# A change to a kernel

A Trainium2 kernel in Tile for eight cores. Each change is traced through the code before it is run; then its result is given, and at the end why.

## The inputs

From the reference program:

~~~python
kernel_name = 'mk_prb_d1_jaxref_r8_fe87ec'
~~~

The reference program's inputs, by name, type and shape, before any split over the cores:

~~~text
L0_attn_x: bfloat16 [32, 256, 128]
L0_attn_Wq: bfloat16 [128, 128]
L0_attn_Wk: bfloat16 [128, 128]
L0_attn_Wv: bfloat16 [128, 128]
L0_attn_Wo: bfloat16 [128, 128]
L0_attn_last_k_init: bfloat16 [63, 16, 8]
L0_attn_last_v_init: bfloat16 [63, 16, 8]
L0_ffn_gate_w: bfloat16 [32, 128]
L0_ffn_gate_bias: bfloat16 [32]
L0_ffn_w_gate: bfloat16 [32, 64, 128]
L0_ffn_w_up: bfloat16 [32, 64, 128]
L0_ffn_w_down: bfloat16 [32, 128, 64]
L0_ffn_sh_gate: bfloat16 [128, 128]
L0_ffn_sh_up: bfloat16 [128, 128]
L0_ffn_sh_down: bfloat16 [128, 128]
~~~

## The kernel

This version passes the check below. Lines that stand in the diff are not repeated here, as marked.

~~~python
import concourse.bass as bass
import concourse.tile as tile
from concourse import mybir
BF = mybir.dt.bfloat16
F32 = mybir.dt.float32
ALU = mybir.AluOpType
ACTF = mybir.ActivationFunctionType
AX = mybir.AxisListType
def input_shard_spec():
    return {"L0_attn_x": (("core_a", "core_b", "hbm"), None, None)}
def kernel(tc, ins, outs):
    nc = tc.nc
    x = ins["L0_attn_x"]
    out = outs[0]
    with tc.sbuf_pool(name="const", bufs=1) as cp, tc.sbuf_pool(name="big", bufs=1) as bp, \
# ... lines 16 to 22 stand in the diff
        gw = cp.tile([32, 128], BF, name="gw")
        wg = bp.tile([128, 17, 128], BF, name="wg")
        wu = bp.tile([128, 17, 128], BF, name="wu")
        wgT = bp.tile([128, 2176], BF, name="wgT")
        wuT = bp.tile([128, 2176], BF, name="wuT")
        wdT = bp.tile([128, 2176], BF, name="wdT")
        wd = bp.tile([128, 2176], BF, name="wd")
        kini = cp.tile([64, 128], BF, name="kini")
        vini = cp.tile([64, 128], BF, name="vini")
        nc.vector.memset(kini[:], 0.0)
        nc.vector.memset(vini[:], 0.0)
        gb = cp.tile([128, 32], BF, name="gb")
# ... lines 35 to 45 stand in the diff
        nc.sync.dma_start(out=vini[1:64, :], in_=ins["L0_attn_last_v_init"].rearrange("w h d -> w (h d)"))
        nc.sync.dma_start(out=wu[:, 16], in_=ins["L0_ffn_sh_up"][:, :])
        nc.sync.dma_start(out=wd[:, 0:2048].rearrange("h (e i) -> h e i", e=32), in_=ins["L0_ffn_w_down"].rearrange("e h i -> h e i"))
        nc.sync.dma_start(out=wd[:, 2048:2176], in_=ins["L0_ffn_sh_down"][:, :])
        def wchunk(w, k):
            return w[:, 128 * k:128 * k + 128]
        def dchunk(k):
# ... lines 53 to 100 stand in the diff
        kT = bp.tile([128, 4, 320], BF, name="kT")
        qT = bp.tile([128, 1024], BF, name="qT")
        qbd = bp.tile([128, 4, 1024], BF, name="qbd")
        V4 = bp.tile([128, 16, 544], BF, name="V4")
        V4d = V4[:].rearrange("p b (h x) -> p b h x", x=136)[:, :, :, 0:128].rearrange("p b h (j y) -> p b h j y", y=32)[:, :, :, :, 0:8]
        OT = bp.tile([128, 4, 128, 2], BF, name="OT")
        wT4 = bp.tile([128, 4, 128], BF, name="wT4")
        gwT = cp.tile([128, 32], BF, name="gwT")
# ... lines 109 to 172 stand in the diff
            nc.tensor.matmul(g_ps[:], wchunk(wgT, k), xTf[:, 512 * c:512 * c + 512], start=True, stop=True)
# ... lines 174 to 243 stand in the diff
            hx = wk.tile([16, 2], F32, name="hx")
# ... lines 245 to 250 stand in the diff
            nc.vector.tensor_reduce(out=b1[:], in_=t2[0:1, 0:16], axis=AX.X, op=ALU.max)
# ... lines 252 to 276 stand in the diff
                lo = 256 * s + 64 * (b - 1)
                if b == 0:
                    nc.tensor.matmul(mm[64:128, 0:128], xTf[:, 256 * s:256 * s + 64], wT4[:, 2], start=True, stop=True)
                else:
                    nc.tensor.matmul(mm[:, 128 * b:128 * b + 128], xTf[:, lo:lo + 128], wT4[:, 2], start=True, stop=True)
# ... lines 282 to 323 stand in the diff
            nc.vector.tensor_scalar_max(dn[:], o_ps[:, 256:320], 2.0 ** -120)
            rd = wk.tile([128, 64], BF, name="rd", bufs=2)
            with nc.allow_low_precision("softmax weights are bf16"):
# ... lines 327 to 381 stand in the diff
                cc.remote_dma_broadcast_einops(allr[:, c], res[:, 4 * c:4 * c + 4].rearrange("p n d -> p (n d)"), remote_sem=cc.sems[c], repeat="R p f -> S p R f")
            for c in range(2):
                cc.wait_inc(cc.sems[c], 16, acquire=[allr[:, c]])
                for r in range(8):
                    eng = nc.sync if r % 2 == 0 else nc.scalar
                    eng.dma_start(out=ov[:, r, 2 * c:2 * c + 2], in_=allr[:, c, r].rearrange("p (s two d) -> p s two d", s=2, two=2))
~~~

## The check

Each version is built for the chip and then run in the instruction-level simulator with its race detector on. The run must end, and the outputs must be finite and agree with the reference within bounds. A version can fail by a data race, a semaphore race, a deadlock, NaN or inf, wrong values, a read of memory that it has not written, or a refusal by the build. The simulator fills memory that was never written with NaN and refuses most reads of bytes that still belong to an earlier tile. Tile gives a tile its slot at its first write; tiles of one tag take their slots in the order in which the code first writes them, while other ready work may be reordered; a deadlock over slots is found when the kernel is built.

## Change 1, to the kernel above

~~~diff
--- before.py
+++ after.py
@@ -16,7 +16,7 @@
             tc.sbuf_pool(name="work", bufs=1) as wk, tc.psum_pool(name="ps", bufs=1) as pp:
         def bank(tag, bufs, name=None, dt=F32):
             return pp.tile([128, 512 if dt == F32 else 1024], dt, name=name or tag, tag=tag, bufs=bufs)
-        G = lambda dt=F32: bank("g", 3, dt=dt)
+        G = lambda dt=F32: bank("g", 4, dt=dt)
         x_sb = bp.tile([128, 4, 2, 128], BF, name="x_sb")
         xv = x.rearrange("s (p two) d -> p s two d", two=2)
         w4 = bp.tile([128, 4, 128], BF, name="w4")
@@ -35,11 +35,11 @@
         rows = lambda nme: ins[nme].rearrange("e i h -> (e i) h").rearrange("(p k) h -> p k h", k=16)
         nc.sync.dma_start(out=x_sb[:, 0:2], in_=xv[:, 0:2])
         nc.scalar.dma_start(out=x_sb[:, 2:4], in_=xv[:, 2:4])
+        for i, nme in enumerate(("L0_attn_Wq", "L0_attn_Wk", "L0_attn_Wv", "L0_attn_Wo")):
+            nc.sync.dma_start(out=w4[:, i], in_=ins[nme][:, :])
         nc.sync.dma_start(out=gw[:], in_=ins["L0_ffn_gate_w"][:, :])
         nc.sync.dma_start(out=wg[:, 0:16], in_=rows("L0_ffn_w_gate"))
-        for i, nme in enumerate(("L0_attn_Wq", "L0_attn_Wk", "L0_attn_Wv", "L0_attn_Wo")):
-            nc.sync.dma_start(out=w4[:, i], in_=ins[nme][:, :])
-        nc.scalar.dma_start(out=kini[1:64, :], in_=ins["L0_attn_last_k_init"].rearrange("w h d -> w (h d)"))
+        nc.sync.dma_start(out=kini[1:64, :], in_=ins["L0_attn_last_k_init"].rearrange("w h d -> w (h d)"))
         nc.sync.dma_start(out=gb[:], in_=ins["L0_ffn_gate_bias"][:].partition_broadcast(128))
         nc.sync.dma_start(out=wg[:, 16], in_=ins["L0_ffn_sh_gate"][:, :])
         nc.sync.dma_start(out=wu[:, 0:16], in_=rows("L0_ffn_w_up"))
@@ -53,48 +53,15 @@
             return wd[:, k:2048:16] if k < 16 else wd[:, 2048:2176]
         ones = cp.tile([128, 128], F32, name="ones")
         nc.gpsimd.memset(ones[:], 1.0)
+        identf = cp.tile([128, 128], F32, name="identf")
+        nc.gpsimd.affine_select(out=identf[:], in_=ones[:], pattern=[[-1, 128]], compare_op=ALU.is_equal, fill=0.0, base=0, channel_multiplier=1)
         mhalf = cp.tile([128, 8], F32, name="mhalf")
         nc.gpsimd.memset(mhalf[:], -0.5)
-        identf = cp.tile([128, 128], F32, name="identf")
-        nc.gpsimd.affine_select(out=identf[:], in_=ones[:], pattern=[[-1, 128]], compare_op=ALU.is_equal, fill=0.0, base=0, channel_multiplier=1)
         ident = cp.tile([128, 128], BF, name="ident")
         nc.vector.tensor_copy(ident[:], identf[:])
-        hm = cp.tile([128, 4], F32, name="hm")
-        nc.vector.tensor_reduce(out=hm[:], in_=identf[:].rearrange("p (j h d) -> p h j d", j=4, h=4), axis=AX.XY, op=ALU.add)
-        nc.vector.tensor_scalar_mul(hm[:], hm[:], 8.0 ** -0.5)
-        rep4 = cp.tile([32, 32, 4], BF, name="rep4")
-        nc.vector.tensor_copy(rep4[:], ident[0:32, 0:32].unsqueeze(2).to_broadcast([32, 32, 4]))
-        osel = cp.tile([128, 4, 4, 32], BF, name="osel")
-        nc.gpsimd.affine_select(out=osel[:], in_=ones[:, 0:32].unsqueeze(1).unsqueeze(1).to_broadcast([128, 4, 4, 32]), pattern=[[-8, 4], [-1, 4], [1, 32]], compare_op=ALU.is_equal, fill=0.0, base=0, channel_multiplier=0)
-        irow = cp.tile([128, 16, 8], BF, name="irow")
-        nc.gpsimd.memset(irow[:], 0.0)
-        nc.gpsimd.memset(irow[:, :, 4:8], 1.0)
-        icol = cp.tile([128, 512], BF, name="icol")
-        nc.gpsimd.memset(icol[:], 0.0)
-        nc.gpsimd.memset(icol[0:1, 256:320], 1.0)
-        bd16 = cp.tile([128, 16], BF, name="bd16")
-        m8 = cp.tile([128, 8], F32, name="m8")
-        esel = cp.tile([128, 4, 16, 8], BF, name="esel")
-        with nc.allow_low_precision("exact 0/1 sums"):
-            nc.vector.tensor_reduce(out=bd16[:], in_=identf[:].rearrange("p (g d) -> p g d", d=8), axis=AX.X, op=ALU.add)
-        nc.vector.tensor_reduce(out=m8[:], in_=identf[:].rearrange("p (g d) -> p d g", d=8), axis=AX.X, op=ALU.add)
-        for b in range(4):
-            nc.vector.tensor_scalar_mul(esel[:, b], bd16[:].unsqueeze(2).to_broadcast([128, 16, 8]), m8[:, b:b + 1])
-        zer = cp.tile([128, 128], F32, name="zer")
-        nc.gpsimd.memset(zer[:], 0.0)
-        bm0 = cp.tile([128, 64], F32, name="bm0")
-        bandn = cp.tile([128, 64], BF, name="bandn")
-        nc.gpsimd.affine_select(out=bm0[:], in_=zer[:, 0:64], pattern=[[-1, 64]], compare_op=ALU.is_ge, fill=-1e30, base=-1, channel_multiplier=1)
-        nc.gpsimd.affine_select(out=bandn[:], in_=bm0[:], pattern=[[1, 64]], compare_op=ALU.is_ge, fill=-1e30, base=64, channel_multiplier=-1)
-        am0 = cp.tile([128, 128], F32, name="am0")
-        amask = cp.tile([128, 128], BF, name="amask")
-        for hf in range(2):
-            ps = slice(64 * hf, 64 * hf + 64)
-            nc.gpsimd.affine_select(out=am0[ps], in_=zer[ps], pattern=[[1, 128]], compare_op=ALU.is_ge, fill=-1e30, base=-1, channel_multiplier=-1)
-            nc.gpsimd.affine_select(out=amask[ps], in_=am0[ps], pattern=[[-1, 128]], compare_op=ALU.is_ge, fill=-1e30, base=64, channel_multiplier=1)
-        band2 = cp.tile([128, 2, 64], BF, name="band2")
-        one_r = cp.tile([1, 128], BF, name="one_r")
-        nc.vector.memset(one_r[:], 1.0)
+        warm = cp.tile([1, 8], F32, name="warm")
+        nc.vector.memset(warm[:], 0.0)
+        nc.scalar.activation(out=warm[:], in_=warm[:], func=ACTF.Silu)
         xT = bp.tile([128, 4, 128, 2], BF, name="xT")
         xTl = bp.tile([128, 4, 128, 2], BF, name="xTl")
         xTf = xT[:].rearrange("h s p two -> h (s p two)")
@@ -109,64 +76,91 @@
         cbc = bp.tile([128, 1024], BF, name="cbc")
         negm = bp.tile([128, 4, 2, 128], BF, name="negm")
         negmT = bp.tile([128, 4, 2, 128], BF, name="negmT")
-        nc.vector.memset(negm[:, 0], 0.0)
+        pe_order = tc.manual_schedule(engines={mybir.EngineType.PE})
+        pe_order.__enter__()
+        def wtrans(dst, chunk, k0, k1, copy, t):
+            for k in range(k0, k1):
+                nc.tensor.transpose(t[:, 128 * (k - k0):128 * (k - k0) + 128], chunk(k), ident[:])
+            copy(dst[:, 128 * k0:128 * k1], t[:, 0:128 * (k1 - k0)])
+        act_copy = lambda o, i: nc.scalar.copy(out=o, in_=i)
+        dve_copy = lambda o, i: nc.vector.tensor_copy(o, i)
         st = wk.tile([128, 8, 6], F32, name="st")
         mv = wk.tile([128, 8, 2], F32, name="mv")
         xn8 = x_sb[:].rearrange("p s two d -> p (s two) d")
         xf = wk.tile([128, 8, 128], F32, name="xf")
         rstd = wk.tile([128, 8], F32, name="rstd")
         nbias = wk.tile([128, 8], F32, name="nbias")
-        tp = G(BF)
+        with tc.high_priority():
+            for half in range(2):
+                sl = slice(4 * half, 4 * half + 4)
+                for n in range(4 * half, 4 * half + 4):
+                    nc.vector.bn_stats(out=st[:, n], in_=xn8[:, n])
+                for n in range(4 * half, 4 * half + 4):
+                    nc.vector.bn_aggr(out=mv[:, n], in_=st[:, n])
+                nc.vector.tensor_scalar_add(mv[:, sl, 1], mv[:, sl, 1], 1e-5)
+                nc.gpsimd.tensor_tensor(out=rstd[:, sl], in0=mv[:, sl, 1], in1=mhalf[:, 0:4], op=ALU.pow)
+                nc.vector.scalar_tensor_tensor(out=nbias[:, sl], in0=mv[:, sl, 0], scalar=-1.0, in1=rstd[:, sl], op0=ALU.mult, op1=ALU.mult)
+        tp = bank("u", 2, dt=BF)
         for i in range(4):
             nc.tensor.transpose(tp[:, 128 * i:128 * i + 128], w4[:, i], ident[:])
         nc.tensor.transpose(tp[:, 512:544], gw[:], ident[0:32, 0:32])
-        nc.tensor.transpose(tp[:, 576:640], kini[:], ident[0:64, 0:64])
         nc.scalar.copy(out=wT4[:].rearrange("p a b -> p (a b)"), in_=tp[:, 0:512])
         nc.scalar.copy(out=gwT[:], in_=tp[:, 512:544])
-        nc.scalar.copy(out=kT[:, :, 0:64], in_=tp[:, 576:640].unsqueeze(1).to_broadcast([128, 4, 64]))
-        def wtrans(dst, chunk, k0, k1, copy, tag):
-            t = G(BF) if tag == "g" else bank("u", 2, dt=BF)
-            for k in range(k0, k1):
-                nc.tensor.transpose(t[:, 128 * (k - k0):128 * (k - k0) + 128], chunk(k), ident[:])
-            copy(dst[:, 128 * k0:128 * k1], t[:, 0:128 * (k1 - k0)])
-        act_copy = lambda o, i: nc.scalar.copy(out=o, in_=i)
-        dve_copy = lambda o, i: nc.vector.tensor_copy(o, i)
+        wtrans(wgT, lambda k: wg[:, k], 0, 8, dve_copy, bank("u", 2, dt=BF))
         for half in range(2):
-            sl = slice(4 * half, 4 * half + 4)
-            for n in range(4 * half, 4 * half + 4):
-                nc.vector.bn_stats(out=st[:, n], in_=xn8[:, n])
-                nc.vector.bn_aggr(out=mv[:, n], in_=st[:, n])
-            nc.vector.tensor_scalar_add(mv[:, sl, 1], mv[:, sl, 1], 1e-5)
-            nc.gpsimd.tensor_tensor(out=rstd[:, sl], in0=mv[:, sl, 1], in1=mhalf[:, 0:4], op=ALU.pow)
-            nc.vector.scalar_tensor_tensor(out=nbias[:, sl], in0=mv[:, sl, 0], scalar=-1.0, in1=rstd[:, sl], op0=ALU.mult, op1=ALU.mult)
             xps = G()
-            for n in range(4 * half, 4 * half + 4):
-                if n % 2:
-                    nc.vector.tensor_scalar(out=xf[:, n], in0=xn8[:, n], scalar1=rstd[:, n:n + 1], scalar2=nbias[:, n:n + 1], op0=ALU.mult, op1=ALU.add)
-                else:
-                    nc.scalar.activation(out=xf[:, n], in_=xn8[:, n], func=ACTF.Identity, scale=rstd[:, n:n + 1], bias=nbias[:, n:n + 1])
-                nc.tensor.transpose(xps[:, 128 * (n % 4):128 * (n % 4) + 128], xf[:, n], identf[:])
-            src = xps[:].rearrange("h (s two p) -> h s p two", s=2, two=2)
-            nc.scalar.copy(out=xT[:, 2 * half:2 * half + 2], in_=src)
-            nc.vector.tensor_tensor(out=xTl[:, 2 * half:2 * half + 2], in0=src, in1=xT[:, 2 * half:2 * half + 2], op=ALU.subtract)
-        wtrans(wgT, lambda k: wg[:, k], 0, 8, act_copy, "u")
+            with tc.high_priority():
+                for n in range(4 * half, 4 * half + 4):
+                    if n % 2:
+                        nc.vector.tensor_scalar(out=xf[:, n], in0=xn8[:, n], scalar1=rstd[:, n:n + 1], scalar2=nbias[:, n:n + 1], op0=ALU.mult, op1=ALU.add)
+                    else:
+                        nc.scalar.activation(out=xf[:, n], in_=xn8[:, n], func=ACTF.Identity, scale=rstd[:, n:n + 1], bias=nbias[:, n:n + 1])
+                    nc.tensor.transpose(xps[:, 128 * (n % 4):128 * (n % 4) + 128], xf[:, n], identf[:])
+                src = xps[:].rearrange("h (s two p) -> h s p two", s=2, two=2)
+                nc.scalar.copy(out=xT[:, 2 * half:2 * half + 2], in_=src)
+                nc.vector.tensor_tensor(out=xTl[:, 2 * half:2 * half + 2], in0=src, in1=xT[:, 2 * half:2 * half + 2], op=ALU.subtract)
+        hm = cp.tile([128, 4], F32, name="hm")
+        nc.vector.tensor_reduce(out=hm[:], in_=identf[:].rearrange("p (j h d) -> p h j d", j=4, h=4), axis=AX.XY, op=ALU.add)
+        nc.vector.tensor_scalar_mul(hm[:], hm[:], 8.0 ** -0.5)
+        rep4 = cp.tile([32, 32, 4], BF, name="rep4")
+        nc.vector.tensor_copy(rep4[:], ident[0:32, 0:32].unsqueeze(2).to_broadcast([32, 32, 4]))
+        nc.vector.memset(negm[:, 0], 0.0)
+        zer = cp.tile([128, 128], F32, name="zer")
+        nc.gpsimd.memset(zer[:], 0.0)
+        am0 = cp.tile([128, 128], F32, name="am0")
+        amask = cp.tile([128, 128], BF, name="amask")
+        for hf in range(2):
+            ps = slice(64 * hf, 64 * hf + 64)
+            nc.gpsimd.affine_select(out=am0[ps], in_=zer[ps], pattern=[[1, 128]], compare_op=ALU.is_ge, fill=-1e30, base=-1, channel_multiplier=-1)
+            nc.gpsimd.affine_select(out=amask[ps], in_=am0[ps], pattern=[[-1, 128]], compare_op=ALU.is_ge, fill=-1e30, base=64, channel_multiplier=1)
+        bm0 = cp.tile([128, 64], F32, name="bm0")
+        bandn = cp.tile([128, 64], BF, name="bandn")
+        nc.gpsimd.affine_select(out=bm0[:], in_=zer[:, 0:64], pattern=[[-1, 64]], compare_op=ALU.is_ge, fill=-1e30, base=-1, channel_multiplier=1)
+        nc.gpsimd.affine_select(out=bandn[:], in_=bm0[:], pattern=[[1, 64]], compare_op=ALU.is_ge, fill=-1e30, base=64, channel_multiplier=-1)
+        osel = cp.tile([128, 4, 4, 32], BF, name="osel")
+        nc.gpsimd.affine_select(out=osel[:], in_=ones[:, 0:32].unsqueeze(1).unsqueeze(1).to_broadcast([128, 4, 4, 32]), pattern=[[-8, 4], [-1, 4], [1, 32]], compare_op=ALU.is_equal, fill=0.0, base=0, channel_multiplier=0)
+        irow = cp.tile([128, 16, 8], BF, name="irow")
+        nc.gpsimd.memset(irow[:], 0.0)
+        nc.gpsimd.memset(irow[:, :, 4:8], 1.0)
+        icol = cp.tile([128, 64], BF, name="icol")
+        nc.gpsimd.memset(icol[:], 0.0)
+        nc.gpsimd.memset(icol[0:1, :], 1.0)
         for q in range(4):
             nc.gpsimd.memset(V4[:, 4 * q:4 * q + 4].bitcast(F32), 0.0)
-        lg = bank("u", 2)
-        for n in range(8):
-            s, two = n // 2, n % 2
-            nc.tensor.matmul(lg[:, 32 * n:32 * n + 32], xT[:, s, :, two], gwT[:], start=True, stop=False)
-            nc.tensor.matmul(lg[:, 32 * n:32 * n + 32], xTl[:, s, :, two], gwT[:], start=False, stop=True)
-        sg = wk.tile([128, 8, 32], F32, name="sg")
-        nc.scalar.activation(out=sg[:].rearrange("p n e -> p (n e)"), in_=lg[:, 0:256], func=ACTF.Tanh, scale=0.5)
-        for half in range(2):
+        nc.gpsimd.tensor_copy(V4d[0:64, 0:16:4], vini[:].rearrange("p (j h d) -> p h j d", j=4, h=4).unsqueeze(1).to_broadcast([64, 4, 4, 4, 8]))
+        bd16 = cp.tile([128, 16], BF, name="bd16")
+        m8 = cp.tile([128, 8], F32, name="m8")
+        esel = cp.tile([128, 4, 16, 8], BF, name="esel")
+        band2 = cp.tile([128, 2, 64], BF, name="band2")
+        one_r = cp.tile([1, 128], BF, name="one_r")
+        def qk(i, half):
             cs = slice(512 * half, 512 * half + 512)
             mm = G()
-            nc.tensor.matmul(mm[:], wT4[:, 0], xTf[:, cs], start=True, stop=True)
-            nc.scalar.copy(out=qT[:, cs], in_=mm[:])
-            mm = G()
-            nc.tensor.matmul(mm[:], wT4[:, 1], xTf[:, cs], start=True, stop=True)
-            nc.scalar.copy(out=kT[:, 2 * half:2 * half + 2, 64:320], in_=mm[:].rearrange("p (s t) -> p s t", s=2))
+            nc.tensor.matmul(mm[:], wT4[:, i], xTf[:, cs], start=True, stop=True)
+            if i == 0:
+                nc.scalar.copy(out=qT[:, cs], in_=mm[:])
+            else:
+                nc.scalar.copy(out=kT[:, 2 * half:2 * half + 2, 64:320], in_=mm[:].rearrange("p (s t) -> p s t", s=2))
         sls = {}
         def gate(c, k):
             g_ps = G()
@@ -174,70 +168,92 @@
             sl = wk.tile([128, 512], BF, name="sl", bufs=34)
             nc.scalar.activation(out=sl[:], in_=g_ps[:], func=ACTF.Silu)
             sls[c, k] = sl
-        for k in range(8):
-            gate(0, k)
-        wtrans(wgT, lambda k: wg[:, k], 8, 16, act_copy, "u")
-        wtrans(wgT, lambda k: wg[:, k], 16, 17, act_copy, "u")
-        nc.vector.tensor_scalar(out=sg[:], in0=sg[:], scalar1=0.5, scalar2=0.5, op0=ALU.mult, op1=ALU.add)
-        sc = wk.tile([128, 8, 32], F32, name="sc")
-        nc.vector.tensor_tensor(out=sc[:], in0=sg[:], in1=gb[:].unsqueeze(1).to_broadcast([128, 8, 32]), op=ALU.add)
-        s5 = sc[:].rearrange("p n (g a b) -> p (n g) a b", g=8, a=2)
-        pmx = wk.tile([128, 64, 2], F32, name="pmx")
-        psm = wk.tile([128, 64, 2], F32, name="psm")
-        nc.vector.tensor_tensor(out=pmx[:], in0=s5[:, :, :, 0], in1=s5[:, :, :, 1], op=ALU.max)
-        nc.vector.tensor_tensor(out=psm[:], in0=s5[:, :, :, 0], in1=s5[:, :, :, 1], op=ALU.add)
-        gs = wk.tile([128, 64], F32, name="gs")
-        gs2 = wk.tile([128, 64], F32, name="gs2")
-        nc.vector.tensor_tensor(out=gs[:], in0=pmx[:, :, 0], in1=pmx[:, :, 1], op=ALU.add)
-        nc.vector.tensor_tensor(out=gs2[:], in0=psm[:, :, 0], in1=psm[:, :, 1], op=ALU.max)
-        nc.vector.tensor_tensor(out=gs[:], in0=gs[:], in1=gs2[:], op=ALU.max)
-        g8 = wk.tile([128, 8, 8], F32, name="g8")
-        gr = wk.tile([128, 8, 8], F32, name="gr")
-        for n in range(8):
-            nc.vector.max(out=g8[:, n], in_=gs[:, 8 * n:8 * n + 8])
-        nc.vector.memset(g8[:, :, 4:8], 3e38)
-        for n in range(8):
-            nc.vector.match_replace(out=gr[:, n], in_to_replace=g8[:, n], in_values=gs[:, 8 * n:8 * n + 8], imm_value=-3e38)
-        gm = wk.tile([128, 64], F32, name="gm")
-        nc.vector.tensor_scalar(out=gm[:], in0=gr[:].rearrange("p a b -> p (a b)"), scalar1=-3e38, scalar2=None, op0=ALU.is_equal)
-        mk = wk.tile([128, 8, 32], F32, name="mk")
-        nc.vector.tensor_tensor(out=mk[:].rearrange("p n (g a) -> p (n g) a", a=4), in0=sc[:].rearrange("p n (g a) -> p (n g) a", a=4), in1=gm[:].unsqueeze(2).to_broadcast([128, 64, 4]), op=ALU.mult)
-        t8 = wk.tile([128, 8, 8], F32, name="t8")
-        mr = wk.tile([128, 8, 32], F32, name="mr")
-        for n in range(8):
-            nc.vector.max(out=t8[:, n], in_=mk[:, n])
-        for n in range(8):
-            nc.vector.match_replace(out=mr[:, n], in_to_replace=t8[:, n], in_values=mk[:, n], imm_value=-3e38)
-        wv = wk.tile([128, 8, 32], F32, name="wv")
-        nc.vector.scalar_tensor_tensor(out=wv[:], in0=mr[:], scalar=-3e38, in1=sg[:], op0=ALU.is_equal, op1=ALU.mult)
-        ws = wk.tile([128, 8], F32, name="ws")
-        nc.vector.tensor_reduce(out=ws[:], in_=wv[:], axis=AX.X, op=ALU.add)
-        nc.vector.tensor_scalar_add(ws[:], ws[:], 1e-20)
-        nc.vector.reciprocal(ws[:], ws[:])
-        cb = wk.tile([128, 8, 32], BF, name="cb")
-        nc.vector.scalar_tensor_tensor(out=cb[:], in0=wv[:], scalar=2.5, in1=ws[:].unsqueeze(2).to_broadcast([128, 8, 32]), op0=ALU.mult, op1=ALU.mult)
-        tpc = bank("u", 2, dt=BF)
-        for n in range(8):
-            nc.tensor.transpose(tpc[0:32, 128 * n:128 * n + 128], cb[:, n], ident[:])
-        cT = wk.tile([32, 1024], BF, name="cT")
-        nc.scalar.copy(out=cT[:].rearrange("e (s p two) -> e s p two", s=4, two=2), in_=tpc[0:32].rearrange("e (s two p) -> e s p two", s=4, two=2))
-        for half in range(2):
-            mm = bank("u", 2)
-            nc.tensor.matmul(mm[:], rep4[:].rearrange("e a b -> e (a b)"), cT[:, 512 * half:512 * half + 512], start=True, stop=True)
-            nc.scalar.copy(out=cbc[:, 512 * half:512 * half + 512], in_=mm[:])
+        qk(0, 0)
+        qk(0, 1)
+        qk(1, 0)
+        qk(1, 1)
         for h in range(4):
             nc.vector.tensor_scalar_mul(qbd[:, h, :], qT[:], hm[:, h:h + 1])
+        tk = bank("u", 2, dt=BF)
+        nc.tensor.transpose(tk[:, 0:64], kini[:], ident[0:64, 0:64])
+        nc.scalar.copy(out=kT[:, :, 0:64], in_=tk[:, 0:64].unsqueeze(1).to_broadcast([128, 4, 64]))
+        with nc.allow_low_precision("exact 0/1 sums"):
+            nc.vector.tensor_reduce(out=bd16[:], in_=identf[:].rearrange("p (g d) -> p g d", d=8), axis=AX.X, op=ALU.add)
+        sq = wk.tile([128, 2, 1024], BF, name="sq")
+        nc.vector.tensor_tensor(out=sq[:, 0], in0=qT[:], in1=qT[:], op=ALU.mult)
+        nc.vector.tensor_tensor(out=sq[:, 1].rearrange("p (s t) -> p s t", s=4), in0=kT[:, :, 64:320], in1=kT[:, :, 64:320], op=ALU.mult)
+        nc.vector.memset(one_r[:], 1.0)
+        sg = wk.tile([128, 8, 32], F32, name="sg")
+        def logits():
+            lg = bank("u", 2)
+            for n in range(8):
+                s, two = n // 2, n % 2
+                nc.tensor.matmul(lg[:, 32 * n:32 * n + 32], xT[:, s, :, two], gwT[:], start=True, stop=False)
+                nc.tensor.matmul(lg[:, 32 * n:32 * n + 32], xTl[:, s, :, two], gwT[:], start=False, stop=True)
+            nc.scalar.activation(out=sg[:].rearrange("p n e -> p (n e)"), in_=lg[:, 0:256], func=ACTF.Tanh, scale=0.5)
+            yield
+        def route1():
+            nc.gpsimd.tensor_scalar(out=sg[:], in0=sg[:], scalar1=0.5, scalar2=0.5, op0=ALU.mult, op1=ALU.add)
+            sc = wk.tile([128, 8, 32], F32, name="sc")
+            nc.gpsimd.tensor_tensor(out=sc[:], in0=sg[:], in1=gb[:].unsqueeze(1).to_broadcast([128, 8, 32]), op=ALU.add)
+            s5 = sc[:].rearrange("p n (g a b) -> p (n g) a b", g=8, a=2)
+            pmx = wk.tile([128, 64, 2], F32, name="pmx")
+            psm = wk.tile([128, 64, 2], F32, name="psm")
+            nc.vector.tensor_tensor(out=pmx[:], in0=s5[:, :, :, 0], in1=s5[:, :, :, 1], op=ALU.max)
+            nc.gpsimd.tensor_tensor(out=psm[:], in0=s5[:, :, :, 0], in1=s5[:, :, :, 1], op=ALU.add)
+            gs = wk.tile([128, 64], F32, name="gs")
+            gs2 = wk.tile([128, 64], F32, name="gs2")
+            nc.gpsimd.tensor_tensor(out=gs[:], in0=pmx[:, :, 0], in1=pmx[:, :, 1], op=ALU.add)
+            nc.vector.tensor_tensor(out=gs2[:], in0=psm[:, :, 0], in1=psm[:, :, 1], op=ALU.max)
+            nc.vector.tensor_tensor(out=gs[:], in0=gs[:], in1=gs2[:], op=ALU.max)
+            g8 = wk.tile([128, 8, 8], F32, name="g8")
+            gr = wk.tile([128, 8, 8], F32, name="gr")
+            for n in range(8):
+                nc.vector.max(out=g8[:, n], in_=gs[:, 8 * n:8 * n + 8])
+            nc.vector.memset(g8[:, :, 4:8], 3e38)
+            for n in range(8):
+                nc.vector.match_replace(out=gr[:, n], in_to_replace=g8[:, n], in_values=gs[:, 8 * n:8 * n + 8], imm_value=-3e38)
+            gm = wk.tile([128, 64], F32, name="gm")
+            nc.vector.tensor_scalar(out=gm[:], in0=gr[:].rearrange("p a b -> p (a b)"), scalar1=-3e38, scalar2=None, op0=ALU.is_equal)
+            mk = wk.tile([128, 8, 32], F32, name="mk")
+            nc.vector.tensor_tensor(out=mk[:].rearrange("p n (g a) -> p (n g) a", a=4), in0=sc[:].rearrange("p n (g a) -> p (n g) a", a=4), in1=gm[:].unsqueeze(2).to_broadcast([128, 64, 4]), op=ALU.mult)
+            t8 = wk.tile([128, 8, 8], F32, name="t8")
+            mr = wk.tile([128, 8, 32], F32, name="mr")
+            for n in range(8):
+                nc.vector.max(out=t8[:, n], in_=mk[:, n])
+            for n in range(8):
+                nc.vector.match_replace(out=mr[:, n], in_to_replace=t8[:, n], in_values=mk[:, n], imm_value=-3e38)
+            wv = wk.tile([128, 8, 32], F32, name="wv")
+            nc.vector.scalar_tensor_tensor(out=wv[:], in0=mr[:], scalar=-3e38, in1=sg[:], op0=ALU.is_equal, op1=ALU.mult)
+            ws = wk.tile([128, 8], F32, name="ws")
+            nc.vector.tensor_reduce(out=ws[:], in_=wv[:], axis=AX.X, op=ALU.add)
+            nc.vector.tensor_scalar_add(ws[:], ws[:], 1e-20)
+            nc.vector.reciprocal(ws[:], ws[:])
+            cb = wk.tile([128, 8, 32], BF, name="cb")
+            nc.vector.scalar_tensor_tensor(out=cb[:], in0=wv[:], scalar=2.5, in1=ws[:].unsqueeze(2).to_broadcast([128, 8, 32]), op0=ALU.mult, op1=ALU.mult)
+            route.append(cb)
+        route = []
+        def route2():
+            cb = route[0]
+            tpc = bank("u", 2, dt=BF)
+            for n in range(8):
+                nc.tensor.transpose(tpc[0:32, 128 * n:128 * n + 128], cb[:, n], ident[:])
+            cT = wk.tile([32, 1024], BF, name="cT")
+            nc.scalar.copy(out=cT[:].rearrange("e (s p two) -> e s p two", s=4, two=2), in_=tpc[0:32].rearrange("e (s two p) -> e s p two", s=4, two=2))
+            yield
+            for half in range(2):
+                mm = bank("u", 2)
+                nc.tensor.matmul(mm[:], rep4[:].rearrange("e a b -> e (a b)"), cT[:, 512 * half:512 * half + 512], start=True, stop=True)
+                nc.scalar.copy(out=cbc[:, 512 * half:512 * half + 512], in_=mm[:])
+            yield
         def shift():
-            sq = wk.tile([128, 2, 1024], BF, name="sq")
-            nc.gpsimd.tensor_tensor(out=sq[:, 0], in0=qT[:], in1=qT[:], op=ALU.mult)
-            kv = kT[:, :, 64:320]
-            nc.gpsimd.tensor_tensor(out=sq[:, 1].rearrange("p (s t) -> p s t", s=4), in0=kv, in1=kv, op=ALU.mult)
             bn = bank("u", 2)
             for i in range(2):
                 for n in range(8):
                     nc.tensor.matmul(bn[:, 128 * i + 16 * n:128 * i + 16 * n + 16], sq[:, i, 128 * n:128 * n + 128], bd16[:], start=True, stop=True)
             nm = wk.tile([128, 2, 16], BF, name="nm")
             nc.vector.tensor_reduce(out=nm[:], in_=bn[:, 0:256].rearrange("p (i n g) -> p i g n", i=2, n=8), axis=AX.X, op=ALU.max)
+            yield
             t = bank("u", 2, dt=BF)
             for i in range(2):
                 nc.tensor.transpose(t[0:16, 128 * i:128 * i + 128], nm[:, i], ident[:])
@@ -245,6 +261,7 @@
             nc.vector.tensor_reduce(out=hx[:], in_=t[0:16, 0:256].rearrange("p (i n) -> p i n", i=2), axis=AX.X, op=ALU.max)
             hp = wk.tile([16, 1], BF, name="hp")
             nc.vector.tensor_tensor(out=hp[:], in0=hx[:, 0:1], in1=hx[:, 1:2], op=ALU.mult)
+            yield
             t2 = bank("u", 2, dt=BF)
             nc.tensor.transpose(t2[0:1, 0:16], hp[:], ident[0:16, 0:16])
             b1 = wk.tile([1, 1], F32, name="b1")
@@ -252,25 +269,33 @@
             nc.vector.tensor_scalar(out=b1[:], in0=b1[:], scalar1=-1.05 / 1280.0, scalar2=40.0, op0=ALU.mult, op1=ALU.add)
             nb = wk.tile([1, 1], BF, name="nb")
             nc.vector.tensor_scalar_min(nb[:], b1[:], 0.0)
+            yield
             t3 = bank("u", 2)
             nc.tensor.matmul(t3[:, 0:1], one_r[:], nb[:], start=True, stop=True)
             ncol = wk.tile([128, 1], F32, name="ncol")
             nc.vector.tensor_copy(ncol[:], t3[:, 0:1])
             nc.vector.tensor_copy(band2[:, 1], bandn[:])
             nc.vector.tensor_scalar(out=band2[:, 0], in0=bandn[:], scalar1=ncol[:, 0:1], scalar2=None, op0=ALU.add)
+            yield
         def maxpath(b, sp):
-            for j in range(4):
-                m_ps = G()
-                nc.tensor.matmul(m_ps[:], ident[:], amask[:].unsqueeze(1).to_broadcast([128, 4, 128]), start=True, stop=False, skip_group_check=True)
-                js = slice(32 * j, 32 * j + 32)
+            for jp in range(2):
+                ms = {}
+                for j in (2 * jp, 2 * jp + 1):
+                    ms[j] = bank("u", 2)
+                    nc.tensor.matmul(ms[j][:], ident[:], amask[:].unsqueeze(1).to_broadcast([128, 4, 128]), start=True, stop=False, skip_group_check=True)
                 for h in range(4):
                     for hf in range(2):
-                        s = 2 * sp + hf
-                        nc.tensor.matmul(m_ps[64 * hf:64 * hf + 64, 128 * h:128 * h + 128], qbd[js, h, 256 * s + 64 * b:256 * s + 64 * b + 64], kT[js, s, 64 * b:64 * b + 128], start=False, stop=True, skip_group_check=True)
-                nc.vector.tensor_reduce(out=negm[:, b, sp, 4 * j:4 * j + 4], in_=m_ps[:].rearrange("p (h r) -> p h r", h=4), axis=AX.X, op=ALU.max, negate=True)
+                        for j in ms:
+                            js = slice(32 * j, 32 * j + 32)
+                            s = 2 * sp + hf
+                            nc.tensor.matmul(ms[j][64 * hf:64 * hf + 64, 128 * h:128 * h + 128], qbd[js, h, 256 * s + 64 * b:256 * s + 64 * b + 64], kT[js, s, 64 * b:64 * b + 128], start=False, stop=True, skip_group_check=True)
+                for j in ms:
+                    nc.vector.tensor_reduce(out=negm[:, b, sp, 4 * j:4 * j + 4], in_=ms[j][:].rearrange("p (h r) -> p h r", h=4), axis=AX.X, op=ALU.max, negate=True)
+                yield
             t = bank("u", 2, dt=BF)
             nc.tensor.transpose(t[:, 0:128], negm[:, b, sp], ident[:])
             nc.vector.tensor_copy(negmT[:, b, sp], t[:, 0:128])
+            yield
         def vseq(s):
             mm = bank("u", 2)
             for b in range(4):
@@ -282,42 +307,54 @@
             m4 = mm[:].rearrange("p (b j h d) -> p b h j d", b=4, j=4, h=4)
             nc.scalar.copy(out=V4d[64:128, 4 * s], in_=m4[64:128, 0])
             nc.scalar.copy(out=V4d[:, 4 * s + 1:4 * s + 4], in_=m4[:, 1:4])
+            yield
+        def wtrans_g(*a):
+            wtrans(*a, bank("u", 2, dt=BF))
+            yield
         mins = wk.tile([128, 4], F32, name="mins")
-        def attn_seq(s, true_max):
-            o_ps = bank("o", 1)
-            nc.tensor.matmul(o_ps[:], irow[:].rearrange("p a b -> p (a b)"), icol[:], start=True, stop=False, skip_group_check=True)
-            for pair in ((1, 2), (3, 0)):
-                pts = []
+        o_of = {}
+        def scores(s, pair, true_max, fill):
+            sps = [G() for j in range(4)]
+            for j in range(4):
+                if true_max:
+                    msk = bandn[:].unsqueeze(1).to_broadcast([128, 8, 64])
+                elif pair[0] == 1:
+                    msk = band2[:, 0].unsqueeze(1).to_broadcast([128, 8, 64])
+                else:
+                    msk = band2[:].unsqueeze(2).to_broadcast([128, 2, 4, 64])
+                nc.tensor.matmul(sps[j][:], ident[:], msk, start=True, stop=False, skip_group_check=True)
+                for i, b in enumerate(pair):
+                    if b == 0 or true_max:
+                        for h in range(4):
+                            hd = 4 * j + h
+                            nc.tensor.matmul(sps[j][:, 256 * i + 64 * h:256 * i + 64 * h + 64], ident[:, hd:hd + 1].to_broadcast([128, 128]), negmT[:, b, s // 2, 64 * (s % 2):64 * (s % 2) + 64], start=False, stop=False, skip_group_check=True)
+                fill()
+            for i, b in enumerate(pair):
+                c0 = 256 * s + 64 * b
                 for j in range(4):
                     js = slice(32 * j, 32 * j + 32)
-                    s_ps = G()
-                    if true_max:
-                        msk = bandn[:].unsqueeze(1).to_broadcast([128, 8, 64])
-                    elif pair[0] == 1:
-                        msk = band2[:, 0].unsqueeze(1).to_broadcast([128, 8, 64])
-                    else:
-                        msk = band2[:].unsqueeze(2).to_broadcast([128, 2, 4, 64])
-                    nc.tensor.matmul(s_ps[:], ident[:], msk, start=True, stop=False, skip_group_check=True)
-                    for i, b in enumerate(pair):
-                        if b == 0 or true_max:
-                            for h in range(4):
-                                hd = 4 * j + h
-                                nc.tensor.matmul(s_ps[:, 256 * i + 64 * h:256 * i + 64 * h + 64], ident[:, hd:hd + 1].to_broadcast([128, 128]), negmT[:, b, s // 2, 64 * (s % 2):64 * (s % 2) + 64], start=False, stop=False, skip_group_check=True)
-                    for i, b in enumerate(pair):
-                        c0 = 256 * s + 64 * b
-                        nc.tensor.matmul(s_ps[:, 256 * i:256 * i + 256], kT[js, s, 64 * b:64 * b + 128], qbd[js, :, c0:c0 + 64], start=False, stop=True, skip_group_check=True)
-                    pt = wk.tile([128, 2, 4, 64], BF, name="pt", bufs=10)
-                    nc.scalar.activation(out=pt[:].rearrange("p a b c -> p (a b c)"), in_=s_ps[:], func=ACTF.Exp)
-                    pts.append(pt)
-                    yield
-                for i, b in enumerate(pair):
-                    blk = 4 * s + b
-                    for h in range(4):
-                        for j in range(4):
-                            nc.tensor.matmul(o_ps[32 * j:32 * j + 32, 64 * b:64 * b + 64], V4[:, blk, 128 * h + 32 * j:128 * h + 32 * j + 32], pts[j][:, i, h], start=False, stop=True, skip_group_check=True)
-                    for h in range(4):
-                        for j in range(4):
-                            nc.tensor.matmul(o_ps[32 * j:32 * j + 32, 256:320], osel[:, h, b], pts[j][:, i, h], start=False, stop=True, skip_group_check=True)
+                    nc.tensor.matmul(sps[j][:, 256 * i:256 * i + 256], kT[js, s, 64 * b:64 * b + 128], qbd[js, :, c0:c0 + 64], start=False, stop=True, skip_group_check=True)
+            pts = []
+            for j in range(4):
+                pt = wk.tile([128, 2, 4, 64], BF, name="pt", bufs=10)
+                nc.scalar.activation(out=pt[:].rearrange("p a b c -> p (a b c)"), in_=sps[j][:], func=ACTF.Exp)
+                pts.append(pt)
+            return pts
+        def weighted(s, pair, pts):
+            if s not in o_of:
+                o_of[s] = bank("acc" if s == 1 else "o", 1)
+                nc.tensor.matmul(o_of[s][:, 256:320], irow[:].rearrange("p a b -> p (a b)"), icol[:], start=True, stop=False, skip_group_check=True)
+            o_ps = o_of[s]
+            for i, b in enumerate(pair):
+                blk = 4 * s + b
+                for h in range(4):
+                    for j in range(4):
+                        nc.tensor.matmul(o_ps[32 * j:32 * j + 32, 64 * b:64 * b + 64], V4[:, blk, 128 * h + 32 * j:128 * h + 32 * j + 32], pts[j][:, i, h], start=False, stop=True, skip_group_check=True)
+                for h in range(4):
+                    for j in range(4):
+                        nc.tensor.matmul(o_ps[32 * j:32 * j + 32, 256:320], osel[:, h, b], pts[j][:, i, h], start=False, stop=True, skip_group_check=True)
+        def norm1(s, true_max):
+            o_ps = o_of[s]
             osb = wk.tile([128, 256], F32, name="osb", bufs=2)
             nc.scalar.copy(out=osb[:], in_=o_ps[:, 0:256])
             dn = wk.tile([128, 64], F32, name="dn", bufs=2)
@@ -327,55 +364,125 @@
                 nc.vector.reciprocal(rd[:], dn[:])
             if not true_max:
                 nc.vector.tensor_reduce(out=mins[:, s:s + 1], in_=dn[:], axis=AX.X, op=ALU.min)
-            rb = bank("u", 2)
+            return osb, rd
+        def norm2(s, osb, rd):
+            rb = o_of[s]
             for b in range(4):
                 nc.tensor.matmul(rb[:, 64 * b:64 * b + 64], esel[:, b].rearrange("p g d -> p (g d)"), rd[:], start=True, stop=True)
             nc.vector.tensor_tensor(out=OT[:, s].rearrange("p a b -> p (a b)"), in0=osb[:], in1=rb[:, 0:256], op=ALU.mult)
-            yield
-        acc = [bank("acc", 2) for c in range(2)]
+        acc = {}
+        ups = [(c, k) for c in range(2) for k in range(17)]
+        pend = []
+        raw = []
+        routed = []
         def up(c, k):
             cs = slice(512 * c, 512 * c + 512)
-            if k == 0:
-                nc.tensor.matmul(acc[c][:], ident[:], x_sb[:, 2 * c:2 * c + 2].rearrange("p s two d -> p (s two d)"), start=True, stop=False, skip_group_check=True)
             u_ps = bank("u", 2)
             nc.tensor.matmul(u_ps[:], wchunk(wuT, k), xTf[:, cs], start=True, stop=True)
-            a = wk.tile([128, 512], BF, name="a", bufs=14)
+            a = wk.tile([128, 512], BF, name="a", bufs=18)
             nc.vector.tensor_tensor(out=a[:], in0=sls[c, k][:], in1=u_ps[:], op=ALU.mult)
-            if k < 16:
-                (nc.vector if k % 4 == 3 else nc.gpsimd).tensor_tensor(out=a[:], in0=a[:], in1=cbc[:, cs], op=ALU.mult)
+            pend.append((c, k, a))
+            raw.append((c, k, a))
+            if routed:
+                combine()
+        def combine():
+            while raw:
+                c, k, a = raw.pop(0)
+                if k < 16:
+                    (nc.vector if k % 4 == 3 else nc.gpsimd).tensor_tensor(out=a[:], in0=a[:], in1=cbc[:, 512 * c:512 * c + 512], op=ALU.mult)
+        def down(c, k, a):
+            if k == 0:
+                acc[c] = bank("acc", 1)
+                nc.tensor.matmul(acc[c][:], ident[:], x_sb[:, 2 * c:2 * c + 2].rearrange("p s two d -> p (s two d)"), start=True, stop=False, skip_group_check=True)
             av = a[:].rearrange("p (s q two) -> p s q two", s=2, two=2)
             for n in range(4):
                 nc.tensor.matmul(acc[c][:, 128 * n:128 * n + 128], av[:, n // 2, :, n % 2], wdT[:, 128 * k:128 * k + 128], start=False, stop=False, skip_group_check=True)
+        def ffn(limit, lag=5):
+            if len(pend) >= lag:
+                down(*pend.pop(0))
+            if len(ups) > limit:
+                up(*ups.pop(0))
         res = bp.tile([128, 8, 128], BF, name="res")
         allr = bp.tile([128, 2, 8, 512], BF, name="allr")
         def finish(c):
+            while pend and pend[0][0] == c:
+                down(*pend.pop(0))
             for n in range(4):
                 s, two = 2 * c + n // 2, n % 2
                 nc.tensor.matmul(acc[c][:, 128 * n:128 * n + 128], OT[:, s, :, two], wT4[:, 3], start=False, stop=True, skip_group_check=True)
             nc.scalar.copy(out=res[:, 4 * c:4 * c + 4].rearrange("p n d -> p (n d)"), in_=acc[c][:])
-        ups = [(c, k) for c in range(2) for k in range(17)]
-        gates = [(0, k) for k in range(8, 17)] + [(1, k) for k in range(17)]
-        extra = [shift, lambda: maxpath(0, 0), lambda: maxpath(0, 1)]
-        extra += [lambda g=g: wtrans(wuT, lambda k: wu[:, k], 8 * g, min(17, 8 * g + 8), dve_copy, "u") for g in range(3)]
-        extra += [lambda s=s: vseq(s) for s in range(4)]
-        extra += [lambda g=g: wtrans(wdT, dchunk, 8 * g, min(17, 8 * g + 8), dve_copy, "u") for g in range(3)]
-        nc.gpsimd.tensor_copy(V4d[0:64, 0:16:4], vini[:].rearrange("p (j h d) -> p h j d", j=4, h=4).unsqueeze(1).to_broadcast([64, 4, 4, 4, 8]))
-        for i, (c, k) in enumerate(gates):
+        def chain(*gens):
+            for g in gens:
+                yield from g
+        def step(g):
+            next(g, None)
+        wu_t = [wtrans_g(wuT, lambda k: wu[:, k], 8 * g, min(17, 8 * g + 8), dve_copy) for g in range(3)]
+        wd_t = [wtrans_g(wdT, dchunk, 8 * g, min(17, 8 * g + 8), dve_copy) for g in range(3)]
+        wg_t = [wtrans_g(wgT, lambda k: wg[:, k], 8 * g, min(17, 8 * g + 8), dve_copy) for g in range(1, 3)]
+        def attend(batches, fills):
+            prev = None
+            fills = iter(fills)
+            def fill():
+                for f in next(fills, ()):
+                    f()
+            def after(s, pair, pts):
+                weighted(s, pair, pts)
+                if pair[0] == 3:
+                    osb, rd = norm1(s, False)
+                    fill()
+                    fill()
+                    norm2(s, osb, rd)
+            for s, pair in batches:
+                pts = scores(s, pair, False, fill)
+                if prev is not None:
+                    after(*prev)
+                prev = (s, pair, pts)
+            fill()
+            fill()
+            after(*prev)
+            for rest in fills:
+                for f in rest:
+                    f()
+        U = lambda: up(*ups.pop(0))
+        D = lambda: down(*pend.pop(0))
+        S = lambda g: (lambda: step(g))
+        A, B = (1, 2), (3, 0)
+        sh, m0, m1, rt = shift(), maxpath(0, 0), maxpath(0, 1), route2()
+        for g in (wg_t[0], sh, vseq(0), sh, vseq(1), sh, logits(), sh):
+            gate(0, len(sls))
+            step(g)
+        for b in range(4):
+            if b == 0:
+                nc.vector.tensor_reduce(out=m8[:], in_=identf[:].rearrange("p (g d) -> p d g", d=8), axis=AX.X, op=ALU.add)
+            nc.vector.tensor_scalar_mul(esel[:, b], bd16[:].unsqueeze(2).to_broadcast([128, 16, 8]), m8[:, b:b + 1])
+        attend([(0, A), (1, A), (0, B), (1, B)],
+               [[S(m0)], [], [S(m0)], [],
+                [S(m0)], [], [S(wg_t[1]), route1], [],
+                [], [S(wu_t[0])], [], [],
+                [], [S(wu_t[1])], [], [], [S(wu_t[2])], [], [S(wd_t[0])], [], [S(wd_t[1])], [], [S(wd_t[2])]])
+        step(rt)
+        gate(0, len(sls))
+        gate(0, len(sls))
+        step(rt)
+        routed.append(1)
+        todo = [vseq(2), vseq(3), m1, m1, m1]
+        gl = [(0, k) for k in range(10, 17)] + [(1, k) for k in range(17)]
+        for i, (c, k) in enumerate(gl):
             gate(c, k)
-            if extra:
-                extra.pop(0)()
-            elif i % 4 != 3:
-                up(*ups.pop(0))
-        n = 0
-        for s in range(4):
-            for _ in attn_seq(s, False):
-                n += 1
-                if ups and n % 3 != 2:
-                    up(*ups.pop(0))
-        while ups:
-            up(*ups.pop(0))
+            if ups[0][0] == 0:
+                U()
+            if len(pend) >= 5 or (pend and ups[0][0] == 1):
+                D()
+            if i % 4 == 3 and todo:
+                step(todo.pop(0))
+        while todo:
+            step(todo.pop(0))
+        for _ in range(4):
+            U()
         finish(0)
+        attend([(2, A), (2, B), (3, A), (3, B)], [[U, D]] * 11 + [[D], [U]] * 2 + [[D]] * 3)
         finish(1)
+        pe_order.__exit__(None, None, None)
         with tc.collective(replica_groups=[list(range(8))], shared_outs=[allr[:]], sems=2) as cc:
             ov = out.rearrange("(r s) (p two) d -> p r s two d", s=4, two=2)
             for c in range(2):
~~~

### Trace

1. Hunks in order.
- `G` goes from 3 to 4 banks of tag `g`.
- The `w4` load moves earlier, and the `kini` load moves to the sync queue.
- Constants are reordered: `identf` moves up, many selection tiles move down, `icol` shrinks from 512 to 64 columns, and a `warm` tile with a Silu is added.
- `manual_schedule` on PE is entered, the layer-norm statistics get high priority, and `tp` and all `wtrans` tiles take tag `u`.
- `qk`, `qbd`, the `kini` transpose and `sq` are regrouped; logits, routing, shift, maxpath and vseq become generators or functions.
- `attn_seq` splits into `scores`, `weighted`, `norm1` and `norm2`; `o_of[1]` uses tag `acc`; `rb` reuses the bank of `o_of[s]`.
- `acc` becomes one slot; `up` and `down` split, with lists `pend` and `raw`; `a` goes from 14 to 18 slots.
- A new driver with `attend` and fill lists replaces the old loops.

2. PSUM total. Tags are g 4, u 2, o 1, acc 1: 8 banks of 2 KiB. Before it was 3+2+1+2 = 8. It fits exactly.

3. SBUF growth: `a` adds 4 × 1 KiB, `icol` drops 896 bytes, `warm` is tiny. The large tiles (`allr` 16 KiB, `V4` 17 KiB, `sl` 34 KiB, `a` 18 KiB, six weight tiles of 4.25 KiB, and the rest) come to about 180 KiB, well below 208 KiB.

4. Early producers. `ident` and `identf` are written before the first transposes. `mhalf` precedes the `pow`. `hm` precedes the `qbd` loop. `negm[:, 0]` is zeroed before `maxpath` fills 16 of its 128 columns and transposes all of them. `bd16` precedes `shift`. `V4` is zeroed, then `vini` goes to partitions 0:64, then `vseq` writes 64:128 of block 4s and whole blocks 4s+1 to 4s+3. `warm` is written before its activation reads it.

5. The `irow`/`icol` start. Now `o_of[s][:, 256:320]` alone gets `start=True`; previously all 512 columns were zeroed. Do the `start=False` matmuls on columns 0:256 then add to stale bytes? The Trainium skill's PSUM page says a first matmul clears the written bits of the whole 2 KiB bank over every quadrant it writes, and that a later matmul without the flag overwrites where the bit is clear. The output has 128 partitions, so all four quadrants clear. For fixed (j, b), h=0 overwrites a full 32-partition quadrant by 64 columns and h=1..3 accumulate. Pairs (1,2) and (3,0) cover all four b, so `osb` reads only written columns. PE order is fixed as written, so no overwrite can pass ahead of the clear. The seed in 256:320 is unchanged: 1 where p % 8 ≥ 4.

6. `rb = o_of[s]`. `norm2` writes columns 0:256 with `start=True`. Can it destroy `osb` or `dn` sources? `osb` copies 0:256 first, a tracked write-after-read. `dn` reads 256:320 on VectorE; the `norm2` matmuls read `rd`, which derives from `dn`, so the same-bank reads end first. Clearing bits harms nothing, since the accumulation is over. The final multiply has one PSUM input. Closed.

7. Tag `g` in `scores`. Four tiles are live together, with `fill()` between their first writes. Does a fill take a `g` bank? First attend: m0, wg, wu and wd use `u`, and `route1` has no PSUM. Second attend: U uses `u`, D uses `acc`. `gate` is outside both. Each next batch waits only for Exp. Closed by 4 slots.

8. `pt`, 10 slots. At `scores` of batch i+1, the live tiles are batch i (4) and the new 4; batch i-1 was consumed by `after` before that on PE. 8 ≤ 10.

9. Tag `u`. `maxpath` holds both slots: two masks, then interleaved matmuls, then two reductions, with no other `u` inside. Within a pair, row tile j writes only its own `ms[j]`, so the two row tiles of a pair do not share a bank; the next pair's tiles take these slots only after the two reductions. Other users release through an ACT or DVE copy that waits on no later PE instruction. `up` needs `sls[c, k]`: at trip i of `gl`, up(0,i) needs (0,i), and (0,0..9) exist before the loop; trip 10 has gated through (1,3). Closed.

10. Tags `o` and `acc`. First attend: `o_of[0]` on `o`, `o_of[1]` on `acc`, both ended by `norm2` before any `down`. In the `gl` loop, trips 0..3 give pend 1..4; trip 4 pops one; trip 16 leaves 4 after 13 downs; trips 17..20 pop the last four. Trips 21..23 pop nothing. Then four U push (1,0..3). No `down(1,0)` comes before `finish(0)`, so `acc[1]` waits only for the earlier `res` copy. In the second attend, `o_of[3]` is first written in after(3,A), which follows after(2,B) and its `norm2`. No cycle.

11. Second attend counts. ups: 34 - 17 - 4 = 13; U entries 11 + 2 = 13. pend starts at 4; the entries give 16 D out of 17, never popping an empty list, and `finish(1)` flushes the last. `a` has at most about 5 pending against 18 slots.

12. Generators. `shift` yields four times and `sh` is stepped four times, so `band2` exists before `attend`. `m0` yields three times and is stepped in fills 0, 2 and 4, that is in batches (0,A) and (1,A), before (0,B) reads `negmT[:, 0, 0]`. The first fill list has 23 entries and leftovers are drained, so wg, wu and wd transposes all run before `gl`. `m1` and vseq(2), vseq(3) run at trips 3, 7, 11, 15, 19. `rt` is stepped twice, writing `cbc` before `routed` is set. `route1` fills `route` before `route2` reads it.

13. Gates 0..7 need wgT 0..7 (written in the prologue); (0,8..15) need `wg_t[0]`, stepped in the first loop; (0,16) needs `wg_t[1]`, run in the first attend. Each is traced first.

14. `combine` multiplies `a` by `cbc` right after `up` as `routed` is set, and `down` reads it afterwards; k=16 skips it as before. Logic matches the old order of operations.

15. Operands. The new GpSimd work (`sg`, `sc`, `psm`, `gs`, `vini` copy) touches only SBUF. `sq` on VectorE is bf16 elementwise. `m8` is F32 outside the low-precision block; `bd16` is inside one. `manual_schedule` itself is builder behaviour whose code is not printed.

16. Weighing. No fault is found. The riskiest new access is the accumulation into columns 0:256 with no start of their own; it is closed by the whole-bank clear of `o_of[s][:, 256:320] ... start=True` under fixed PE order. The next is the single `acc` slot, closed by `finish(0)` preceding the first `down(1,0)`. The forecast is that the version passes.

Verdict before the run: it passes the check (chance of passing: 83 in 100).

### Result

The version passed the check.

## Why change 1 passed

A near version read memory that it had not written, or went out of bounds:

~~~text
concourse.bass_interp.WorkerFailure: Worker process crashed during simulation: 1 (exit code 1), 2 (exit code 1), 3 (exit code 1), 4 (exit code 1), 5 (exit code 1), 6 (exit code 1), 7 (exit code 1), 8 (exit code 1)
Worker 1 raised RuntimeError: Attempt to read data for sbuf tensor cbc_156 (id: 32) accessed memory that's uninitialized
(The other workers' errors are in this exception's `raised`, and on stderr.)
~~~

From that version to this one (the hunks that bear on the fault; 4 others are left out):

~~~diff
--- before.py
+++ after.py
@@ -374,4 +374,6 @@
         ups = [(c, k) for c in range(2) for k in range(17)]
         pend = []
+        raw = []
+        routed = []
         def up(c, k):
             cs = slice(512 * c, 512 * c + 512)
@@ -380,7 +382,13 @@
             a = wk.tile([128, 512], BF, name="a", bufs=18)
             nc.vector.tensor_tensor(out=a[:], in0=sls[c, k][:], in1=u_ps[:], op=ALU.mult)
-            if k < 16:
-                (nc.vector if k % 4 == 3 else nc.gpsimd).tensor_tensor(out=a[:], in0=a[:], in1=cbc[:, cs], op=ALU.mult)
             pend.append((c, k, a))
+            raw.append((c, k, a))
+            if routed:
+                combine()
+        def combine():
+            while raw:
+                c, k, a = raw.pop(0)
+                if k < 16:
+                    (nc.vector if k % 4 == 3 else nc.gpsimd).tensor_tensor(out=a[:], in0=a[:], in1=cbc[:, 512 * c:512 * c + 512], op=ALU.mult)
         def down(c, k, a):
             if k == 0:
@@ -461,22 +447,39 @@
         D = lambda: down(*pend.pop(0))
         S = lambda g: (lambda: step(g))
-        attend((0, 1), [[U], [U, S(vseq(1))], [U], [U],
-                        [S(wd_t[0]), U], [S(wd_t[1]), U], [S(wd_t[2]), U], [U],
-                        [S(rt), U], [S(vseq(2))], [S(rt), U], [S(vseq(3))],
-                        [], [U],
-                        [D, U], [D], [D, U], [D],
-                        [D], [D, U], [D], [D], [D]])
-        for k in range(17):
-            gate(1, k)
-            if k % 2 and pend:
+        A, B = (1, 2), (3, 0)
+        sh, m0, m1, rt = shift(), maxpath(0, 0), maxpath(0, 1), route2()
+        for g in (wg_t[0], sh, vseq(0), sh, vseq(1), sh, logits(), sh):
+            gate(0, len(sls))
+            step(g)
+        for b in range(4):
+            if b == 0:
+                nc.vector.tensor_reduce(out=m8[:], in_=identf[:].rearrange("p (g d) -> p d g", d=8), axis=AX.X, op=ALU.add)
+            nc.vector.tensor_scalar_mul(esel[:, b], bd16[:].unsqueeze(2).to_broadcast([128, 16, 8]), m8[:, b:b + 1])
+        attend([(0, A), (1, A), (0, B), (1, B)],
+               [[S(m0)], [], [S(m0)], [],
+                [S(m0)], [], [S(wg_t[1]), route1], [],
+                [], [S(wu_t[0])], [], [],
+                [], [S(wu_t[1])], [], [], [S(wu_t[2])], [], [S(wd_t[0])], [], [S(wd_t[1])], [], [S(wd_t[2])]])
+        step(rt)
+        gate(0, len(sls))
+        gate(0, len(sls))
+        step(rt)
+        routed.append(1)
+        todo = [vseq(2), vseq(3), m1, m1, m1]
+        gl = [(0, k) for k in range(10, 17)] + [(1, k) for k in range(17)]
+        for i, (c, k) in enumerate(gl):
+            gate(c, k)
+            if ups[0][0] == 0:
+                U()
+            if len(pend) >= 5 or (pend and ups[0][0] == 1):
                 D()
-            if k % 2 == 0 and ups[0][0] == 0:
-                U()
-        while ups[0][0] == 0:
-            U()
-        for _ in range(3):
+            if i % 4 == 3 and todo:
+                step(todo.pop(0))
+        while todo:
+            step(todo.pop(0))
+        for _ in range(4):
             U()
         finish(0)
-        attend((2, 3), [[U, D]] * 14 + [[D]] * 3)
+        attend([(2, A), (2, B), (3, A), (3, B)], [[U, D]] * 11 + [[D], [U]] * 2 + [[D]] * 3)
         finish(1)
         pe_order.__exit__(None, None, None)
~~~

The place that could most easily break is the read of `cbc` in the FFN up path. `cbc` is written only in the second stage of `route2`, after its first `yield`, so two `step(rt)` calls must be traced before any `up` reads it.

In the near version `up` multiplied by `cbc[:, cs]` at once for `k < 16`. Its first fill list began `[[U], [U, S(vseq(1))], [U], [U],`, while the two `S(rt)` stood in the ninth and eleventh entries. Nine `U` calls (chunks 0 to 8) were therefore traced before any write of `cbc`. The dependencies that Tile itself draws here tie a read only to a write traced earlier, so nothing ordered those reads after it. The message names exactly that buffer: "sbuf tensor cbc_156 ... accessed memory that's uninitialized".

Here no `U` stands in the first `attend`. The second `step(rt)` is traced before `routed.append(1)` and before the `gl` loop, which holds the first `U()`. The `raw`/`combine` deferral would also hold back earlier multiplies, but with this order `routed` is already set at the first `up`, so it never defers. The rule comes from the code and the message.

On a chip. No chip run of this version is shown, and a pass in the simulator leaves that open.

The trace in hindsight. The forecast was right. Step 12 decided it: "`rt` is stepped twice, writing `cbc` before `routed` is set"; step 14 adds that the multiply runs only with `routed` set. Step 16 ranks the start-less columns 0:256 first, whereas the near run failed on `cbc`.

Step 9 is loose: "Other users release through an ACT or DVE copy" is false for `lg` (released by a Tanh), `bn` and the `t` and `t2` of `shift` (a `tensor_reduce` each) and `u_ps` (a multiply); none of these waits on a later PE instruction, so its conclusion stands.

The counts recompute: 23 fills, 13 `U`, 16 `D`, 13 downs by trip 16. Step 3's 180 KiB was an estimate. Step 5's "previously all 512 columns were zeroed" is false for columns 256:320, which already received the seed of 1 where p % 8 ≥ 4. Step 15 counts the `vini` copy as new GpSimd work, but the kernel before already issued it there and the change only moves it. Neither slip bears on the verdict. Step 15 left `manual_schedule` open; the pass settles it for this build and simulation only.

To carry over. When work is moved into generators and fill lists, list for each buffer the step that first writes it and the first call that reads it, in traced order. A generator that has been created but not stepped past the right `yield` has written nothing of what stands behind that `yield`.
